# A change to a kernel

A Trainium2 kernel in raw Bass. Each change is traced through the code before it is run; then its result is given, and at the end why.

## The inputs

From the reference program:

~~~python
kernel_name = 'mk_adj_preln_d2_adj_r2_4b2689'
~~~

The reference program's inputs, by name, type and shape:

~~~text
x: float32 [4096, 128]
adj: float32 [4096, 4096]
L0_gnn_kernel: float32 [128, 128]
L0_gnn_bias: float32 [128]
L0_gnn_beta: float32 [4096]
L1_gnn_W_msg: float32 [128, 128]
L1_gnn_b_msg: float32 [128]
L1_gnn_W_q: float32 [128, 128]
L1_gnn_W_k: float32 [128, 128]
L1_gnn_gate_bias: float32 []
L1_gnn_W_upd: float32 [256, 128]
L1_gnn_b_upd: float32 [128]
L1_gnn_ln_gamma: float32 [128]
L1_gnn_ln_beta: float32 [128]
~~~

## The kernel

This version passes the check below.

~~~python
import concourse.bass as bass
from concourse import mybir
from contextlib import ExitStack
P = 128
N = 4096
F = 128
CHUNKS = N // P
BLOCKS = 4
W = N // BLOCKS
HALF = 512
SUBS = HALF // P
PAIRS = CHUNKS // 2
RING = 4
SIG_RING = 2
HI_RING = 4
LO_RING = 2
LAG = 3
GROUP = 8
LO_BY_POOL = [1, 3, 4, 6, 7]
LO_BY_DVE = []
SPLIT_IN_GROUP = sorted(LO_BY_POOL + LO_BY_DVE)
HI_BY_DVE = [1, 4, 6]
NATIVE_IN_GROUP = [k for k in range(GROUP) if k not in SPLIT_IN_GROUP]
NS, NN = len(SPLIT_IN_GROUP), len(NATIVE_IN_GROUP)
SPLIT0 = [c for c in range(CHUNKS) if c % GROUP in SPLIT_IN_GROUP]
NATIVE0 = [c for c in range(CHUNKS) if c % GROUP in NATIVE_IN_GROUP]
NSPLIT = len(SPLIT0)
POOL0 = [c for c in SPLIT0 if c % GROUP in LO_BY_POOL]
DVE0 = [c for c in SPLIT0 if c % GROUP in LO_BY_DVE]
DVE1 = [c for c in range(CHUNKS) if c % GROUP in HI_BY_DVE]
ACT1 = [c for c in range(CHUNKS) if c not in DVE1]
LN_EPS = 1e-5
F32 = mybir.dt.float32
F32R = mybir.dt.float32r
ALU = mybir.AluOpType
ACT = mybir.ActivationFunctionType
class Slots:
    def __init__(self, start, project, residual, shift, relu, turn, turned, message, msg_copy, msg_lo,
                 msg_turn, m_hi, m_lo):
        self.start, self.project, self.residual, self.shift, self.relu = start, project, residual, shift, relu
        self.turn, self.turned, self.message, self.msg_copy, self.msg_lo = turn, turned, message, msg_copy, msg_lo
        self.msg_turn, self.m_hi, self.m_lo = msg_turn, m_hi, m_lo
IN_LAYER0 = Slots([1, 15], project=0, residual=3, shift=5, relu=5, turn=4, turned=7, message=6, msg_copy=9,
                  msg_lo=10, msg_turn=8, m_hi=11, m_lo=12)
IN_LAYER1 = Slots([1, 12], project=0, residual=1, shift=2, relu=3, turn=4, turned=5, message=6, msg_copy=7,
                  msg_lo=8, msg_turn=8, m_hi=9, m_lo=10)
FIN_START = [3, 13]
FIN_START_LAST = [0, 1]
(SL_UPDATE, SL_SUM, SL_FRELU, SL_FSTATS, SL_FSHIFT, SL_FNORM) = 1, 2, 3, 4, 6, 7
SL_Q, SL_Q_HI, SL_Q_LO = 24, 25, 26
def gnn_kernel(nc, x, adj_t, weights, rows, cols, out):
    ctx = ExitStack()
    with ctx:
        def sb(name, shape, dt=F32):
            return ctx.enter_context(nc.sbuf_tensor(name, shape, dt))
        def pb(name, shape):
            return ctx.enter_context(nc.psum_tensor(name, shape, F32))
        def sem(name):
            return ctx.enter_context(nc.semaphore(name))
        adj = sb("adj", [P, RING, 2, W])
        sig = sb("sig", [P, SIG_RING, W])
        tile_hi = sb("tile_hi", [P, HI_RING, W], F32R)
        tile_lo = sb("tile_lo", [P, LO_RING, W], F32R)
        h_f32 = sb("h_f32", [P, len(NATIVE0), F])
        HQ = max(2 * W, NSPLIT * F)
        hq_hi = sb("hq_hi", [P, HQ], F32R)
        hq_lo = sb("hq_lo", [P, HQ], F32R)
        x1 = sb("x1", [P, CHUNKS, F])
        u1 = sb("u1", [P, CHUNKS, F])
        msg_hi = sb("msg_hi", [P, CHUNKS, F], F32R)
        msg_lo = sb("msg_lo", [P, CHUNKS, F], F32R)
        msgt_hi = sb("msgt_hi", [P, N], F32R)
        msgt_lo = sb("msgt_lo", [P, N], F32R)
        deg_block = sig[:, 1, :]
        agg_sb = sb("agg_sb", [P, W])
        node_a = sb("node_a", [P, SUBS, F])
        node_b = sb("node_b", [P, HALF])
        msgt_f = sb("msgt_f", [P, HALF])
        node_c = sb("node_c", [P, HALF])
        fin_rows = [node_a[:, :, :], msgt_f[:, :].rearrange("p (a f) -> p a f", a=SUBS)]
        fin_out = [node_b[:, :], node_c[:, :]]
        w_sb = sb("w_sb", [P, 6, F])
        W0, WMSG, WU_H, WU_A, WQ_T, WK_T = (w_sb[:, k, :] for k in range(6))
        rows_sb = sb("rows_sb", [P, 4 * F + 1])
        BIAS0, B_UPD, GAMMA, BETA_LN = (rows_sb[:, k * F:(k + 1) * F] for k in range(4))
        GATE_BIAS = rows_sb[:, 4 * F:4 * F + 1]
        cols_sb = sb("cols_sb", [P, CHUNKS + 1])
        B_MSG = cols_sb[:, CHUNKS:CHUNKS + 1]
        g_hi = sb("g_hi", [P, F], F32R)
        g_lo = sb("g_lo", [P, F], F32R)
        ident = sb("ident", [P, P])
        ones = sb("ones", [P, 1])
        minus_half = sb("minus_half", [P, GROUP])
        eps = sb("eps", [P, GROUP])
        stats_sb = sb("stats_sb", [P, 2 * SUBS, 6])
        mean_var_sb = sb("mean_var_sb", [P, 2 * SUBS, 2])
        ve_sb = sb("ve_sb", [P, 3, 2 * SUBS])
        def ln_half(hb):
            rows_h = slice(hb * SUBS, (hb + 1) * SUBS)
            return (stats_sb[:, rows_h, :], mean_var_sb[:, rows_h, :], ve_sb[:, 0, rows_h], ve_sb[:, 1, rows_h],
                    ve_sb[:, 2, rows_h])
        def ln_group(g):
            room = agg_sb[:, 11 * GROUP * g:11 * GROUP * (g + 1)]
            return (room[:, 0:6 * GROUP].rearrange("p (k s) -> p k s", s=6),
                    room[:, 6 * GROUP:8 * GROUP].rearrange("p (k s) -> p k s", s=2),
                    room[:, 8 * GROUP:9 * GROUP], room[:, 9 * GROUP:10 * GROUP], room[:, 10 * GROUP:11 * GROUP])
        inv_deg = sb("inv_deg", [P, W // P])
        agg_ps = pb("agg_ps", [P, W])
        logit_ps = pb("logit_ps", [P, 2, W])
        deg_sum = logit_ps[:, :, :]
        scr = pb("scr", [P, W])
        SCR0, SCR1 = scr[:, 0:HALF], scr[:, HALF:W]
        x_landed = [sem(f"x_landed{g}") for g in range(CHUNKS // GROUP)]
        w_landed = sem("w_landed")
        rows_landed = sem("rows_landed")
        cols_landed = sem("cols_landed")
        adj_landed = [sem(f"adj_landed{r}") for r in range(RING)]
        consts_ready = sem("consts_ready")
        ident_zeroed = sem("ident_zeroed")
        ident_ready = sem("ident_ready")
        bn_done = sem("bn_done")
        stats_ready = sem("stats_ready")
        eps_added = sem("eps_added")
        rstd_ready = sem("rstd_ready")
        shift_ready = sem("shift_ready")
        h_ready = sem("h_ready")
        h_hi_ready = sem("h_hi_ready")
        h_lo_ready = sem("h_lo_ready")
        bias_added = sem("bias_added")
        g_ready = sem("g_ready")
        g_hi_ready = sem("g_hi_ready")
        g_lo_ready = sem("g_lo_ready")
        diagonal_set = sem("diagonal_set")
        deg_added = sem("deg_added")
        deg_done = sem("deg_done")
        adj_hi_ready = sem("adj_hi_ready")
        adj_lo_pool = sem("adj_lo_pool")
        adj_lo_dve = sem("adj_lo_dve")
        adj_used = sem("adj_used")
        sum_copied = sem("sum_copied")
        projected = sem("projected")
        inv_ready = sem("inv_ready")
        x1_ready = sem("x1_ready")
        h2_ready = sem("h2_ready")
        h2_turned = sem("h2_turned")
        h2t_ready = sem("h2t_ready")
        msgt_ready = sem("msgt_ready")
        msgt_copied = sem("msgt_copied")
        u1_ready = sem("u1_ready")
        msgt_split = sem("msgt_split")
        msg_turned = sem("msg_turned")
        msg_hi_ready = sem("msg_hi_ready")
        msg_split = sem("msg_split")
        q_ready = sem("q_ready")
        q_hi_ready = sem("q_hi_ready")
        q_lo_ready = sem("q_lo_ready")
        logit_ready = sem("logit_ready")
        sig_ready = sem("sig_ready")
        squared = sem("squared")
        gate_ready = sem("gate_ready")
        gate_hi_act = sem("gate_hi_act")
        gate_hi_dve = sem("gate_hi_dve")
        gate_lo_ready = sem("gate_lo_ready")
        gate_used = sem("gate_used")
        updated = sem("updated")
        summed = sem("summed")
        frelu_ready = sem("frelu_ready")
        norm_ready = sem("norm_ready")
        scaled = sem("scaled")
        out_stored = sem("out_stored")
        N_GROUPS = CHUNKS // GROUP
        HALVES = 2 * BLOCKS
        def sub(ap, e):
            return ap[:, e * P:(e + 1) * P]
        def half(ap, k):
            return ap[:, k * HALF:(k + 1) * HALF]
        def h_split(c, part):
            return part[:, SPLIT0.index(c) * F:(SPLIT0.index(c) + 1) * F]
        def half_nodes(ap, b, hb):
            return ap[:, bass.ds(b * (W // P) + hb * SUBS, SUBS), :]
        def half_cols(ap, b, hb):
            return ap[:, bass.ds(b * W + hb * HALF, HALF)]
        def pair_of(c):
            return (c // 2) % RING
        def landed(eng, layer, b, c):
            eng.wait_ge(adj_landed[pair_of(c)],
                        (b + layer * BLOCKS) * (16 * PAIRS // RING) + 16 * (c // 2 // RING + 1))
        def diagonal_ready(eng, b, c):
            landed(eng, 0, b, c)
            eng.wait_ge(diagonal_set, b * PAIRS + c // 2 + 1)
        def place_free(eng, b, s, ring, first):
            if s >= ring:
                eng.wait_ge(adj_used, b * CHUNKS + SPLIT0[s - ring] + 1)
            elif not first:
                eng.wait_ge(adj_used, (b - 1) * CHUNKS + SPLIT0[s - ring] + 1)
        def wait_adj_lo(eng, b, c):
            if c in POOL0:
                eng.wait_ge(adj_lo_pool, b * len(POOL0) + POOL0.index(c) + 1)
            else:
                eng.wait_ge(adj_lo_dve, b * len(DVE0) + DVE0.index(c) + 1)
        def wait_gate_hi(eng, b, c):
            if c in ACT1:
                eng.wait_ge(gate_hi_act, b * len(ACT1) + ACT1.index(c) + 1)
            else:
                eng.wait_ge(gate_hi_dve, b * len(DVE1) + DVE1.index(c) + 1)
        def prev(b, c, back, first):
            if first and c < back:
                return None
            return b * CHUNKS + (c - back + 1)
        block = ctx.enter_context(nc.Block())
        @block.sync
        def _(sp):
            def load(layer, b, p, first=False):
                done = b * CHUNKS + 2 * (p - RING) + 2
                if first and p < RING and layer == 1:
                    done += BLOCKS * CHUNKS
                if layer == 0 and not first:
                    done = sp.snap(done)
                if layer == 0 and (p >= RING or not first) or layer == 1 and first and p < RING:
                    sp.wait_ge(adj_used, done)
                    sp.wait_ge(deg_added, done)
                elif layer == 1:
                    sp.wait_ge(gate_lo_ready, done)
                src = adj_t[bass.ds(b, 1), p].rearrange("o p g i -> (o p) g i")
                sp.dma_start(adj[:, p % RING, :, :], src).then_inc(adj_landed[p % RING], 16)
            for p in range(PAIRS):
                for g in (2 * p, 2 * p + 1) if 2 * p < N_GROUPS else ():
                    sp.dma_start(x1[:, g * GROUP:(g + 1) * GROUP, :], x[g]).then_inc(x_landed[g], 16)
                load(0, 0, p, first=True)
            with sp.Fori(1, BLOCKS) as b:
                for p in range(PAIRS):
                    load(0, b, p)
            for p in range(PAIRS):
                load(1, 0, p, first=True)
            def store(b, hb):
                sp.wait_ge(scaled, 3 * (2 * b + hb + 1))
                dst = out[bass.ds(2 * b + hb, 1)].rearrange("o p n -> (o p) n")
                sp.dma_start(dst, fin_out[hb]).then_inc(out_stored, 16)
            with sp.Fori(1, BLOCKS) as b:
                for p in range(PAIRS):
                    load(1, b, p)
                    for hb in range(2):
                        if p == (FIN_START[hb] + SL_FNORM + 3) // 2 + RING:
                            store(b - 1, hb)
            for hb in range(2):
                store(BLOCKS - 1, hb)
            sp.wait_ge(out_stored, 16 * HALVES)
        @block.tensor
        def _(pe):
            def split_products(dst, w_hi, w_lo, m_hi, m_lo, start, stop, before_lo=None):
                for k, (wt, mv) in enumerate([(w_hi, m_hi), (w_lo, m_hi), (w_hi, m_lo)]):
                    if k == 2 and before_lo is not None:
                        before_lo()
                    for hf in range(2):
                        mm = pe.matmul(half(dst, hf), wt, mv(hf), start=start and k == 0, stop=stop and k == 2)
                return mm
            pe.wait_ge(w_landed, 16)
            pe.matmul(SCR0[:, 0:F], WQ_T, WK_T, start=True, stop=True).then_inc(g_ready, 1)
            def tile0(b, c, first):
                if first and c % GROUP == 0:
                    pe.wait_ge(h_ready, c // GROUP + 1)
                    pe.wait_ge(h_lo_ready, c // GROUP + 1)
                start, stop = c == 0, c == CHUNKS - 1
                if c in NATIVE0:
                    diagonal_ready(pe, b, c)
                    for hf in range(2):
                        if start and not first:
                            pe.wait_ge(sum_copied, 2 * (b - 1) + hf + 1)
                        mm = pe.matmul(half(agg_ps, hf), h_f32[:, NATIVE0.index(c), :],
                                       half(adj[:, pair_of(c), c % 2, :], hf), start=start, stop=stop)
                else:
                    s = SPLIT0.index(c)
                    if start and not first:
                        pe.wait_ge(sum_copied, 2 * b)
                    pe.wait_ge(adj_hi_ready, b * NSPLIT + s + 1)
                    mm = split_products(agg_ps, h_split(c, hq_hi), h_split(c, hq_lo),
                                        lambda hf: half(tile_hi[:, s % HI_RING, :], hf),
                                        lambda hf: half(tile_lo[:, s % LO_RING, :], hf), start, stop,
                                        lambda: wait_adj_lo(pe, b, c))
                mm.then_inc(adj_used, 1)
            def epilogue0(b, slot, sl):
                for hb in range(2):
                    at, r = slot - sl.start[hb], 2 * b + hb
                    if at == sl.project:
                        pe.wait_ge(sum_copied, 2 * b + 2)
                        if hb == 0:
                            pe.wait_ge(deg_done, b + 1)
                        if not (isinstance(b, int) and b == 0 and hb == 0):
                            pe.wait_ge(msg_split, r)
                            pe.wait_ge(msgt_copied, 2 * r)
                        else:
                            pe.wait_ge(g_lo_ready, 1)
                        if hb == 0:
                            for e in range(W // P):
                                pe.matmul(SCR1[:, e:e + 1], sub(deg_block, e), ones[:, 0:1], start=True, stop=True)
                        for e in range(SUBS):
                            mm = pe.matmul(sub(SCR0, e), sub(agg_sb, hb * SUBS + e), W0, start=True, stop=True)
                        mm.then_inc(projected, 1)
                    if at == sl.turn:
                        pe.wait_ge(h2_ready, r + 1)
                        for e in range(SUBS):
                            mm = pe.transpose(sub(SCR0, e), node_a[:, e, :], ident[:, :])
                        mm.then_inc(h2_turned, 1)
                    if at == sl.message:
                        pe.wait_ge(h2t_ready, r + 1)
                        pe.matmul(SCR1, WMSG, node_b[:, :], start=True, stop=True).then_inc(msgt_ready, 1)
                        for e in range(SUBS):
                            mm = pe.matmul(sub(SCR0, e), sub(node_b, e), WU_H, start=True, stop=True)
                        mm.then_inc(msgt_ready, 1)
                    if at == sl.msg_turn:
                        pe.wait_ge(u1_ready, r + 1)
                        pe.wait_ge(msgt_copied, 2 * (r + 1))
                        for e in range(SUBS):
                            mm = pe.transpose(sub(SCR0, e), sub(msgt_f, e), ident[:, :])
                        mm.then_inc(msg_turned, 1)
            def query(b_next):
                for k, (wt, mv) in enumerate([(g_hi, msgt_hi), (g_lo, msgt_hi), (g_hi, msgt_lo)]):
                    for hf in range(2):
                        mm = pe.matmul(half(scr, hf), wt[:, :], half_cols(mv, b_next, hf), start=k == 0, stop=k == 2)
                mm.then_inc(q_ready, 1)
            def logits(b, c, first):
                if c == 0:
                    pe.wait_ge(q_lo_ready, b + 1)
                if first and c in (0, 24, 28):
                    pe.wait_ge(msgt_split, HALVES if c == 28 else HALVES - 1 if c == 24 else HALVES - 2)
                free = prev(b, c, 2, first)
                if free is not None:
                    pe.wait_ge(sig_ready, free)
                par = b % 2
                split_products(logit_ps[:, c % 2, :], sub(msgt_hi, c), sub(msgt_lo, c),
                               lambda hf: half_cols(hq_hi, par, hf),
                               lambda hf: half_cols(hq_lo, par, hf), True, True).then_inc(logit_ready, 1)
            def aggregate(b, c, first):
                t = b * CHUNKS + c
                if c == 0:
                    pe.wait_ge(sum_copied, 2 * (BLOCKS + b))
                if first and c in (0, 24, 28):
                    pe.wait_ge(msg_split, HALVES if c == 28 else HALVES - 1 if c == 24 else HALVES - 2)
                wait_gate_hi(pe, b, c)
                split_products(agg_ps, msg_hi[:, c, :], msg_lo[:, c, :],
                               lambda hf: half(tile_hi[:, c % HI_RING, :], hf),
                               lambda hf: half(tile_lo[:, c % LO_RING, :], hf), c == 0, c == CHUNKS - 1,
                               lambda: pe.wait_ge(gate_lo_ready, t + 1)).then_inc(gate_used, 1)
            def epilogue1(b, slot, start=FIN_START):
                for hb in range(2):
                    at, r = slot - start[hb], 2 * b + hb
                    if at == SL_UPDATE:
                        pe.wait_ge(sum_copied, 2 * (BLOCKS + b + 1))
                        pe.wait_ge(q_lo_ready, b + 2)
                        for e in range(SUBS):
                            mm = pe.matmul(sub(half(scr, hb), e), sub(agg_sb, hb * SUBS + e), WU_A, start=True, stop=True)
                        mm.then_inc(updated, 1)
            for c in range(CHUNKS):
                tile0(0, c, True)
            pe.wait_ge(ident_ready, 1)
            with pe.Fori(1, BLOCKS) as b:
                for c in range(CHUNKS):
                    tile0(b, c, False)
                    epilogue0(b - 1, c, IN_LAYER0)
            pe.wait_ge(msg_split, HALVES - 2)
            query(0)
            for c in range(CHUNKS):
                logits(0, c, True)
                if c >= LAG:
                    aggregate(0, c - LAG, True)
                epilogue0(BLOCKS - 1, c, IN_LAYER1)
                if c == SL_Q:
                    pe.wait_ge(msg_split, HALVES)
                    query(1)
            with pe.Fori(1, BLOCKS) as b:
                for c in range(CHUNKS):
                    logits(b, c, False)
                    if c >= LAG:
                        aggregate(b, c - LAG, False)
                    else:
                        aggregate(b - 1, CHUNKS - LAG + c, False)
                    epilogue1(b - 1, c)
                    if c == SL_Q:
                        pe.wait_ge(summed, 2 * b)
                        query((b + 1) % BLOCKS)
            for c in range(CHUNKS - LAG, CHUNKS):
                aggregate(BLOCKS - 1, c, False)
            for slot in range(SL_FNORM + 2):
                epilogue1(BLOCKS - 1, slot, FIN_START_LAST)
        @block.scalar
        def _(act):
            act.dma_start(rows_sb[:, :], rows.partition_broadcast(P)).then_inc(rows_landed, 16)
            act.dma_start(cols_sb[:, :], cols).then_inc(cols_landed, 16)
            act.dma_start(w_sb[:, :, :], weights).then_inc(w_landed, 16)
            def h_group(g):
                _, _, _, rstd, shift = ln_group(g)
                act.wait_ge(shift_ready, g + 1)
                for k in range(GROUP):
                    c = g * GROUP + k
                    dst = (h_f32[:, NATIVE0.index(c), :] if c in NATIVE0
                           else u1[:, g * NS + SPLIT_IN_GROUP.index(k), :])
                    i = act.activation(dst, x1[:, c, :], ACT.Relu, bias=shift[:, k:k + 1], scale=rstd[:, k:k + 1])
                i.then_inc(h_ready, 1)
                act.wait_ge(h_ready, g + 1)
                act.activation(hq_hi[:, g * NS * F:(g + 1) * NS * F],
                               u1[:, g * NS:(g + 1) * NS, :].rearrange("p a f -> p (a f)"),
                               ACT.Copy).then_inc(h_hi_ready, 1)
            def adj_hi(b, c, first):
                s = SPLIT0.index(c)
                diagonal_ready(act, b, c)
                place_free(act, b, s, HI_RING, first)
                act.activation(tile_hi[:, s % HI_RING, :], adj[:, pair_of(c), c % 2, :],
                               ACT.Copy).then_inc(adj_hi_ready, 1)
            def copy_sums(done, count, halves=(0, 1)):
                act.wait_ge(done, count)
                for hf in halves:
                    act.activation(half(agg_sb, hf), half(agg_ps, hf), ACT.Copy).then_inc(sum_copied, 1)
            def epilogue0(b, slot, sl):
                for hb in range(2):
                    at, r = slot - sl.start[hb], 2 * b + hb
                    if at == sl.relu:
                        act.wait_ge(shift_ready, N_GROUPS + r + 1)
                        _, _, _, rstd, shift = ln_half(hb)
                        for e in range(SUBS):
                            i = act.activation(node_a[:, e, :], x1[:, bass.ds(b * (W // P) + hb * SUBS + e, 1), :],
                                               ACT.Relu, bias=shift[:, e:e + 1], scale=rstd[:, e:e + 1])
                        i.then_inc(h2_ready, 1)
                    if at == sl.turned:
                        act.wait_ge(h2_turned, r + 1)
                        act.activation(node_b[:, :], SCR0, ACT.Copy).then_inc(h2t_ready, 1)
                    if at == sl.msg_copy:
                        act.wait_ge(msgt_ready, 2 * r + 1)
                        act.activation(msgt_f[:, :], SCR1, ACT.Identity, bias=B_MSG).then_inc(msgt_copied, 1)
                        act.activation(half_cols(msgt_hi, b, hb), SCR1, ACT.Identity,
                                       bias=B_MSG).then_inc(msgt_copied, 1)
                    if at == sl.m_hi:
                        act.wait_ge(msg_turned, r + 1)
                        act.activation(half_nodes(msg_hi, b, hb),
                                       SCR0.rearrange("p (a f) -> p a f", a=SUBS), ACT.Copy).then_inc(msg_hi_ready, 1)
            def q_hi(b_next):
                act.wait_ge(q_ready, b_next + 1)
                act.activation(hq_hi[:, bass.ds((b_next % 2) * W, W)], scr[:, :], ACT.Copy).then_inc(q_hi_ready, 1)
            def square(b, c):
                landed(act, 1, b, c)
                pair = adj[:, pair_of(c), :, :]
                act.activation(pair, pair, ACT.Square).then_inc(squared, 1)
            def sigmoid(b, c, first):
                act.wait_ge(logit_ready, b * CHUNKS + c + 1)
                free = prev(b, c, SIG_RING, first)
                if free is not None:
                    act.wait_ge(gate_ready, free)
                if first and c == 1:
                    act.wait_ge(projected, HALVES - 1)
                act.activation(sig[:, c % SIG_RING, :], logit_ps[:, c % 2, :], ACT.Sigmoid,
                               bias=GATE_BIAS, scale=float(F) ** -0.5).then_inc(sig_ready, 1)
            def gate_hi(b, c, first=False):
                act.wait_ge(gate_ready, b * CHUNKS + c + 1)
                free = prev(b, c, HI_RING, first)
                if free is not None:
                    act.wait_ge(gate_used, free)
                act.activation(tile_hi[:, c % HI_RING, :], adj[:, pair_of(c), c % 2, :],
                               ACT.Copy).then_inc(gate_hi_act, 1)
            def epilogue1(b, slot, start=FIN_START):
                for hb in range(2):
                    at, r = slot - start[hb], 2 * b + hb
                    if at == SL_FRELU:
                        act.wait_ge(summed, r + 1)
                        act.activation(fin_rows[hb], fin_rows[hb], ACT.Relu).then_inc(frelu_ready, 1)
                    if at == SL_FNORM:
                        act.wait_ge(shift_ready, N_GROUPS + HALVES + r + 1)
                        _, _, _, rstd, shift = ln_half(hb)
                        for e in range(SUBS):
                            i = act.activation(sub(fin_out[hb], e), fin_rows[hb][:, e, :], ACT.Identity,
                                               bias=shift[:, e:e + 1], scale=rstd[:, e:e + 1])
                        i.then_inc(norm_ready, 1)
            h_group(0)
            for c in range(CHUNKS):
                if c in (2, 8, 16):
                    h_group(c // 8 + 1)
                if c == 5:
                    act.wait_ge(g_ready, 1)
                    act.activation(g_hi[:, :], SCR0[:, 0:F], ACT.Copy).then_inc(g_hi_ready, 1)
                if c in SPLIT0:
                    adj_hi(0, c, True)
            with act.Fori(1, BLOCKS) as b:
                for c in range(CHUNKS):
                    if c in SPLIT0:
                        adj_hi(b, c, False)
                    if c == 0:
                        copy_sums(adj_used, b * CHUNKS)
                    epilogue0(b - 1, c, IN_LAYER0)
            copy_sums(adj_used, BLOCKS * CHUNKS)
            act.wait_ge(rows_landed, 16)
            q_hi(0)
            square(0, 0)
            for c in range(CHUNKS):
                sigmoid(0, c, True)
                if c - 1 in ACT1:
                    gate_hi(0, c - 1, True)
                if c % 2 == 0 and c + 2 < CHUNKS:
                    square(0, c + 2)
                epilogue0(BLOCKS - 1, c, IN_LAYER1)
                if c == SL_Q_HI:
                    q_hi(1)
            with act.Fori(1, BLOCKS) as b:
                for c in range(CHUNKS):
                    if c == 0:
                        square(b, 0)
                    sigmoid(b, c, False)
                    if c - 1 in ACT1:
                        gate_hi(b, c - 1)
                    if c == 0 and CHUNKS - 1 in ACT1:
                        gate_hi(b - 1, CHUNKS - 1)
                    if c == LAG - 1:
                        copy_sums(gate_used, b * CHUNKS)
                    if c % 2 == 0 and c + 2 < CHUNKS:
                        square(b, c + 2)
                    epilogue1(b - 1, c)
                    if c == SL_Q_HI:
                        q_hi(b + 1)
                    if c == CHUNKS - 2:
                        act.wait_ge(out_stored, 32 * b)
            if CHUNKS - 1 in ACT1:
                gate_hi(BLOCKS - 1, CHUNKS - 1)
            copy_sums(gate_used, BLOCKS * CHUNKS)
            for slot in range(SL_FNORM + 2):
                epilogue1(BLOCKS - 1, slot, FIN_START_LAST)
        @block.vector
        def _(dve):
            dve.memset(ones[:, :], 1.0).then_inc(consts_ready, 1)
            dve.memset(minus_half[:, :], -0.5).then_inc(consts_ready, 1)
            dve.memset(eps[:, :], LN_EPS).then_inc(consts_ready, 1)
            def partial_stats(parts, ln):
                for k, part in enumerate(parts):
                    i = dve.bn_stats(ln[0][:, k, :], part)
                i.then_inc(bn_done, 1)
            def whole_stats(rows_n, ln):
                for k in range(rows_n):
                    i = dve.bn_aggr(ln[1][:, k, :], ln[0][:, k, :])
                i.then_inc(stats_ready, 1)
            def layer_stats(parts, n, ln):
                partial_stats(parts, ln)
                dve.wait_ge(bn_done, n + 1)
                whole_stats(len(parts), ln)
            def layer_shift(n, ln):
                dve.wait_ge(rstd_ready, n + 1)
                dve.scalar_tensor_tensor(out=ln[4], in0=ln[1][:, :, 0], scalar=-1.0,
                                         in1=ln[3], op0=ALU.mult, op1=ALU.mult).then_inc(shift_ready, 1)
            def x_stats(g):
                dve.wait_ge(x_landed[g], 16)
                layer_stats([x1[:, g * GROUP + k, :] for k in range(GROUP)], g, ln_group(g))
            def h_lo(g):
                dve.wait_ge(h_hi_ready, g + 1)
                cols_g = slice(g * NS * F, (g + 1) * NS * F)
                dve.tensor_tensor(hq_lo[:, cols_g], u1[:, g * NS:(g + 1) * NS, :].rearrange("p a f -> p (a f)"),
                                  hq_hi[:, cols_g].bitcast(F32), ALU.subtract).then_inc(h_lo_ready, 1)
            def set_diagonal(b, p):
                landed(dve, 0, b, 2 * p)
                if p // (W // P // 2) != b:
                    dve.sem_inc(diagonal_set, 1)
                    return
                for c in (2 * p, 2 * p + 1):
                    at = sub(adj[:, pair_of(c), c % 2, :], c % (W // P))
                    i = dve.scalar_tensor_tensor(out=at, in0=ident[:, :], scalar=cols_sb[:, c:c + 1], in1=at,
                                                 op0=ALU.mult, op1=ALU.add)
                i.then_inc(diagonal_set, 1)
                dve.wait_ge(diagonal_set, b * PAIRS + p + 1)
            def add_degrees(b, p):
                here = adj[:, p % RING, :, :]
                if p == 1:
                    if b:
                        dve.wait_ge(deg_done, b)
                    dve.tensor_tensor(deg_sum, adj[:, 0, :, :], here, ALU.add).then_inc(deg_added, 4)
                elif 1 < p < PAIRS - 1:
                    dve.wait_ge(deg_added, b * CHUNKS + 2 * p)
                    dve.tensor_tensor(deg_sum, deg_sum, here, ALU.add).then_inc(deg_added, 2)
                elif p == PAIRS - 1:
                    if b > 0:
                        dve.wait_ge(projected, 2 * b - 1)
                    dve.wait_ge(deg_added, (b + 1) * CHUNKS - 2)
                    dve.tensor_tensor(deg_block, deg_sum[:, 0, :], here[:, 0, :], ALU.add).then_inc(deg_added, 1)
                    dve.wait_ge(deg_added, (b + 1) * CHUNKS - 1)
                    dve.tensor_tensor(deg_block, deg_block, here[:, 1, :], ALU.add).then_inc(deg_added, 1)
                    dve.wait_ge(deg_added, (b + 1) * CHUNKS)
                    dve.tensor_tensor(deg_block, deg_sum[:, 1, :], deg_block, ALU.add).then_inc(deg_done, 1)
            def adj_lo(b, c):
                s = SPLIT0.index(c)
                dve.wait_ge(adj_hi_ready, b * NSPLIT + s + 1)
                place_free(dve, b, s, LO_RING, b == 0)
                dve.tensor_tensor(tile_lo[:, s % LO_RING, :], adj[:, pair_of(c), c % 2, :],
                                  tile_hi[:, s % HI_RING, :].bitcast(F32), ALU.subtract).then_inc(adj_lo_dve, 1)
            def epilogue0(b, slot, sl):
                for hb in range(2):
                    at, r = slot - sl.start[hb], 2 * b + hb
                    if at == sl.residual:
                        dve.wait_ge(projected, r + 1)
                        if hb == 0:
                            dve.reciprocal(inv_deg[:, :], SCR1[:, 0:W // P]).then_inc(inv_ready, 1)
                            dve.wait_ge(inv_ready, b + 1)
                            if b == 0:
                                dve.wait_ge(bias_added, N_GROUPS)
                        for e in range(SUBS):
                            c = b * (W // P) + hb * SUBS + e
                            i = dve.scalar_tensor_tensor(
                                out=x1[:, c, :], in0=sub(SCR0, e), scalar=inv_deg[:, hb * SUBS + e:hb * SUBS + e + 1],
                                in1=x1[:, c, :], op0=ALU.mult, op1=ALU.add)
                        i.then_inc(x1_ready, 1)
                        dve.wait_ge(x1_ready, r + 1)
                        layer_stats([x1[:, b * (W // P) + hb * SUBS + e, :] for e in range(SUBS)], N_GROUPS + r,
                                    ln_half(hb))
                    if at == sl.shift:
                        layer_shift(N_GROUPS + r, ln_half(hb))
                    if at == sl.msg_copy:
                        dve.wait_ge(msgt_ready, 2 * r + 2)
                        dve.tensor_tensor(half_nodes(u1, b, hb), SCR0.rearrange("p (a f) -> p a f", a=SUBS),
                                          B_UPD.unsqueeze(1).broadcast_to([P, SUBS, F]), ALU.add).then_inc(u1_ready, 1)
                    if at == sl.msg_lo:
                        dve.wait_ge(msgt_copied, 2 * (r + 1))
                        dve.tensor_tensor(half_cols(msgt_lo, b, hb), msgt_f[:, :],
                                          half_cols(msgt_hi, b, hb).bitcast(F32), ALU.subtract).then_inc(msgt_split, 1)
                    if at == sl.m_lo:
                        dve.wait_ge(msg_hi_ready, r + 1)
                        dve.tensor_tensor(half_nodes(msg_lo, b, hb), SCR0.rearrange("p (a f) -> p a f", a=SUBS),
                                          half_nodes(msg_hi, b, hb).bitcast(F32), ALU.subtract).then_inc(msg_split, 1)
            def q_lo(b_next):
                dve.wait_ge(q_hi_ready, b_next + 1)
                at = bass.ds((b_next % 2) * W, W)
                dve.tensor_tensor(hq_lo[:, at], scr[:, :], hq_hi[:, at].bitcast(F32),
                                  ALU.subtract).then_inc(q_lo_ready, 1)
            def gates(b, c):
                t = b * CHUNKS + c
                dve.wait_ge(squared, b * PAIRS + c // 2 + 1)
                dve.wait_ge(sig_ready, t + 1)
                g = adj[:, pair_of(c), c % 2, :]
                dve.tensor_tensor(g, g, sig[:, c % SIG_RING, :], ALU.mult).then_inc(gate_ready, 1)
            def stats_wait(b, slot):
                for hb in range(2):
                    if slot == FIN_START[hb] + SL_FSTATS + 1:
                        dve.wait_ge(bn_done, N_GROUPS + HALVES + 2 * b + hb + 1)
            def gate_hi(b, c, first=False):
                dve.wait_ge(gate_ready, b * CHUNKS + c + 1)
                free = prev(b, c, HI_RING, first)
                if free is not None:
                    dve.wait_ge(gate_used, free)
                dve.tensor_copy(tile_hi[:, c % HI_RING, :], adj[:, pair_of(c), c % 2, :]).then_inc(gate_hi_dve, 1)
            def gate_lo(b, c, first=False):
                wait_gate_hi(dve, b, c)
                free = prev(b, c, LO_RING, first)
                if free is not None:
                    dve.wait_ge(gate_used, free)
                dve.tensor_tensor(tile_lo[:, c % LO_RING, :], adj[:, pair_of(c), c % 2, :],
                                  tile_hi[:, c % HI_RING, :].bitcast(F32), ALU.subtract).then_inc(gate_lo_ready, 1)
            def epilogue1(b, slot, start=FIN_START):
                for hb in range(2):
                    at, r = slot - start[hb], 2 * b + hb
                    if at == SL_SUM:
                        dve.wait_ge(updated, r + 1)
                        dve.tensor_tensor(fin_rows[hb], half(scr, hb).rearrange("p (a f) -> p a f", a=SUBS),
                                          half_nodes(u1, b, hb), ALU.add).then_inc(summed, 1)
                    if at == SL_FSTATS:
                        dve.wait_ge(frelu_ready, r + 1)
                        partial_stats([fin_rows[hb][:, e, :] for e in range(SUBS)], ln_half(hb))
                        if isinstance(b, int):
                            dve.wait_ge(bn_done, N_GROUPS + HALVES + r + 1)
                            whole_stats(SUBS, ln_half(hb))
                    if at == SL_FSTATS + 1 and not isinstance(b, int):
                        whole_stats(SUBS, ln_half(hb))
                    if at == SL_FSHIFT:
                        layer_shift(N_GROUPS + HALVES + r, ln_half(hb))
            x_stats(0)
            x_stats(1)
            layer_shift(0, ln_group(0))
            dve.wait_ge(cols_landed, 16)
            dve.wait_ge(ident_ready, 1)
            x_stats(2)
            layer_shift(1, ln_group(1))
            set_diagonal(0, 0)
            x_stats(3)
            layer_shift(2, ln_group(2))
            h_lo(0)
            for b in range(BLOCKS):
                for c in range(CHUNKS):
                    if c % 2 == 0:
                        if b or c:
                            set_diagonal(b, c // 2)
                        add_degrees(b, c // 2)
                    if b == 0 and c == 2:
                        layer_shift(3, ln_group(3))
                    if b == 0 and c in (5, 11, 17):
                        h_lo(c // 6 + 1)
                    if b == 0 and c == 6:
                        dve.wait_ge(g_hi_ready, 1)
                        dve.tensor_tensor(g_lo[:, :], SCR0[:, 0:F], g_hi[:, :].bitcast(F32),
                                          ALU.subtract).then_inc(g_lo_ready, 1)
                    if c - 1 in DVE0:
                        adj_lo(b, c - 1)
                    if b:
                        epilogue0(b - 1, c, IN_LAYER0)
            q_lo(0)
            for c in range(CHUNKS):
                gates(0, c)
                if c >= 1:
                    gate_lo(0, c - 1, True)
                if c in DVE1:
                    gate_hi(0, c, True)
                epilogue0(BLOCKS - 1, c, IN_LAYER1)
                if c == SL_Q_LO:
                    q_lo(1)
            with dve.Fori(1, BLOCKS) as b:
                for c in range(CHUNKS):
                    stats_wait(b - 1, c)
                    gates(b, c)
                    if c >= 1:
                        gate_lo(b, c - 1)
                    else:
                        gate_lo(b - 1, CHUNKS - 1)
                    if c in DVE1:
                        gate_hi(b, c)
                    epilogue1(b - 1, c)
                    if c == SL_Q_LO:
                        q_lo(b + 1)
            gate_lo(BLOCKS - 1, CHUNKS - 1)
            for slot in range(SL_FNORM + 2):
                epilogue1(BLOCKS - 1, slot, FIN_START_LAST)
        @block.gpsimd
        def _(pool):
            pool.memset(ident[:, :], 0.0).then_inc(ident_zeroed, 1)
            pool.wait_ge(ident_zeroed, 1)
            pool.affine_select(out=ident[:, :], in_=ident[:, :], compare_op=ALU.not_equal, fill=1.0, base=0,
                               pattern=[[-1, P]], channel_multiplier=1).then_inc(ident_ready, 1)
            pool.wait_ge(consts_ready, 3)
            def inv_std(n, ln):
                rows_n = ln[2].shape[1]
                pool.wait_ge(stats_ready, n + 1)
                pool.tensor_tensor(ln[2], ln[1][:, :, 1], eps[:, 0:rows_n], ALU.add).then_inc(eps_added, 1)
                pool.wait_ge(eps_added, n + 1)
                pool.tensor_tensor(ln[3], ln[2], minus_half[:, 0:rows_n], ALU.pow).then_inc(rstd_ready, 1)
            def adj_lo(b, c, first):
                s = SPLIT0.index(c)
                pool.wait_ge(adj_hi_ready, b * NSPLIT + s + 1)
                place_free(pool, b, s, LO_RING, first)
                pool.tensor_tensor(tile_lo[:, s % LO_RING, :], adj[:, pair_of(c), c % 2, :],
                                   tile_hi[:, s % HI_RING, :].bitcast(F32), ALU.subtract).then_inc(adj_lo_pool, 1)
            for g in range(N_GROUPS):
                inv_std(g, ln_group(g))
            for c in range(CHUNKS):
                if c in POOL0:
                    adj_lo(0, c, True)
                if c % GROUP == GROUP - 1:
                    g = c // GROUP
                    pool.wait_ge(rows_landed, 16)
                    pool.wait_ge(h_ready, g + 1)
                    here = x1[:, g * GROUP:(g + 1) * GROUP, :]
                    pool.tensor_tensor(here, here, BIAS0.unsqueeze(1).broadcast_to([P, GROUP, F]),
                                       ALU.add).then_inc(bias_added, 1)
            with pool.Fori(1, BLOCKS) as b:
                for c in range(CHUNKS):
                    if c in POOL0:
                        adj_lo(b, c, False)
                    for hb in range(2):
                        if c == IN_LAYER0.start[hb] + IN_LAYER0.residual:
                            inv_std(N_GROUPS + 2 * (b - 1) + hb, ln_half(hb))
            for hb in range(2):
                inv_std(N_GROUPS + 2 * (BLOCKS - 1) + hb, ln_half(hb))
            def output_step(step, y, other, r):
                pool.tensor_tensor(y, y, other, [ALU.mult, ALU.add, ALU.add][step]).then_inc(scaled, 1)
                if step < 2:
                    pool.wait_ge(scaled, 3 * r + step + 1)
            with pool.Fori(0, BLOCKS) as b:
                for hb in range(2):
                    r = 2 * b + hb
                    inv_std(N_GROUPS + HALVES + r, ln_half(hb))
                    y = fin_out[hb].rearrange("p (a f) -> p a f", a=SUBS)
                    pool.wait_ge(norm_ready, r + 1)
                    output_step(0, y, GAMMA.unsqueeze(1).broadcast_to([P, SUBS, F]), r)
                    output_step(1, y, BETA_LN.unsqueeze(1).broadcast_to([P, SUBS, F]), r)
                    output_step(2, y, half_nodes(x1, b, hb), r)
def kernel(x, adj, L0_gnn_kernel, L0_gnn_bias, L0_gnn_beta, L1_gnn_W_msg, L1_gnn_b_msg, L1_gnn_W_q, L1_gnn_W_k,
           L1_gnn_gate_bias, L1_gnn_W_upd, L1_gnn_b_upd, L1_gnn_ln_gamma, L1_gnn_ln_beta):
    import numpy as _np
    import concourse.bacc as _bacc
    from concourse import mybir as _mybir
    from concourse.bass_utils import run_bass_kernel_spmd as _run
    a = _np.asarray
    groups = CHUNKS // GROUP
    arrays = {
        "in_x": a(x).reshape(groups, GROUP, P, F).transpose(0, 2, 1, 3),
        "in_adj_t": a(adj).reshape(BLOCKS, W, PAIRS, 2, P).transpose(0, 2, 4, 3, 1),
        "in_weights": _np.stack([a(L0_gnn_kernel), a(L1_gnn_W_msg), a(L1_gnn_W_upd)[:F], a(L1_gnn_W_upd)[F:],
                                 a(L1_gnn_W_q).T, a(L1_gnn_W_k).T], axis=1),
        "in_rows": _np.concatenate([a(L0_gnn_bias), a(L1_gnn_b_upd), a(L1_gnn_ln_gamma), a(L1_gnn_ln_beta),
                                    a(L1_gnn_gate_bias).reshape(1)]),
        "in_cols": _np.concatenate([a(L0_gnn_beta).reshape(CHUNKS, P).T, a(L1_gnn_b_msg).reshape(P, 1)], axis=1),
    }
    arrays = {k: _np.ascontiguousarray(v) for k, v in arrays.items()}
    nc = _bacc.Bacc("TRN2", target_bir_lowering=False, num_devices=1)
    args = [nc.dram_tensor(k, v.shape, _mybir.dt.from_np(v.dtype), kind="ExternalInput").ap()
            for k, v in arrays.items()]
    out = nc.dram_tensor("out_0", (2 * BLOCKS, P, HALF), _mybir.dt.float32, kind="ExternalOutput").ap()
    gnn_kernel(nc, *args, out)
    got = _run(nc, [arrays], core_ids=[0]).results[0]["out_0"]
    return got.reshape(2 * BLOCKS, P, SUBS, F).transpose(0, 2, 1, 3).reshape(N, F)
~~~

## The check

Each version is built for the chip and then run in the instruction-level simulator with its race detector on. The run must end, and the outputs must be finite and agree with the reference within bounds. A version can fail by a data race, a semaphore race, a deadlock, NaN or inf, wrong values, a read of memory that it has not written, or a refusal by the build. The simulator fills memory that was never written with NaN and refuses most reads of bytes that still belong to an earlier tile.

## Change 1, to the kernel above

~~~diff
--- before.py
+++ after.py
@@ -42,8 +42,8 @@
         self.msg_turn, self.m_hi, self.m_lo = msg_turn, m_hi, m_lo
 IN_LAYER0 = Slots([1, 15], project=0, residual=3, shift=5, relu=5, turn=4, turned=7, message=6, msg_copy=9,
                   msg_lo=10, msg_turn=8, m_hi=11, m_lo=12)
-IN_LAYER1 = Slots([1, 12], project=0, residual=1, shift=2, relu=3, turn=4, turned=5, message=6, msg_copy=7,
-                  msg_lo=8, msg_turn=8, m_hi=9, m_lo=10)
+IN_LAYER1 = Slots([1, 12], project=0, residual=1, shift=2, relu=2, turn=4, turned=4, message=6, msg_copy=6,
+                  msg_lo=7, msg_turn=8, m_hi=8, m_lo=9)
 FIN_START = [3, 13]
 FIN_START_LAST = [0, 1]
 (SL_UPDATE, SL_SUM, SL_FRELU, SL_FSTATS, SL_FSHIFT, SL_FNORM) = 1, 2, 3, 4, 6, 7
@@ -166,6 +166,7 @@
         summed = sem("summed")
         frelu_ready = sem("frelu_ready")
         norm_ready = sem("norm_ready")
+        residual_ready = sem("residual_ready")
         scaled = sem("scaled")
         out_stored = sem("out_stored")
         N_GROUPS = CHUNKS // GROUP
@@ -223,9 +224,9 @@
                     sp.wait_ge(gate_lo_ready, done)
                 src = adj_t[bass.ds(b, 1), p].rearrange("o p g i -> (o p) g i")
                 sp.dma_start(adj[:, p % RING, :, :], src).then_inc(adj_landed[p % RING], 16)
+            for g in range(N_GROUPS):
+                sp.dma_start(x1[:, g * GROUP:(g + 1) * GROUP, :], x[g]).then_inc(x_landed[g], 16)
             for p in range(PAIRS):
-                for g in (2 * p, 2 * p + 1) if 2 * p < N_GROUPS else ():
-                    sp.dma_start(x1[:, g * GROUP:(g + 1) * GROUP, :], x[g]).then_inc(x_landed[g], 16)
                 load(0, 0, p, first=True)
             with sp.Fori(1, BLOCKS) as b:
                 for p in range(PAIRS):
@@ -233,14 +234,14 @@
             for p in range(PAIRS):
                 load(1, 0, p, first=True)
             def store(b, hb):
-                sp.wait_ge(scaled, 3 * (2 * b + hb + 1))
+                sp.wait_ge(scaled, 2 * (2 * b + hb + 1))
                 dst = out[bass.ds(2 * b + hb, 1)].rearrange("o p n -> (o p) n")
                 sp.dma_start(dst, fin_out[hb]).then_inc(out_stored, 16)
             with sp.Fori(1, BLOCKS) as b:
                 for p in range(PAIRS):
                     load(1, b, p)
                     for hb in range(2):
-                        if p == (FIN_START[hb] + SL_FNORM + 3) // 2 + RING:
+                        if p == (FIN_START[hb] + SL_FNORM + 2) // 2 + RING:
                             store(b - 1, hb)
             for hb in range(2):
                 store(BLOCKS - 1, hb)
@@ -259,6 +260,7 @@
             def tile0(b, c, first):
                 if first and c % GROUP == 0:
                     pe.wait_ge(h_ready, c // GROUP + 1)
+                if first and c % GROUP == SPLIT_IN_GROUP[0]:
                     pe.wait_ge(h_lo_ready, c // GROUP + 1)
                 start, stop = c == 0, c == CHUNKS - 1
                 if c in NATIVE0:
@@ -320,7 +322,9 @@
                 mm.then_inc(q_ready, 1)
             def logits(b, c, first):
                 if c == 0:
-                    pe.wait_ge(q_lo_ready, b + 1)
+                    if first:
+                        pe.wait_ge(deg_done, BLOCKS)
+                    pe.wait_ge(q_hi_ready, b + 1)
                 if first and c in (0, 24, 28):
                     pe.wait_ge(msgt_split, HALVES if c == 28 else HALVES - 1 if c == 24 else HALVES - 2)
                 free = prev(b, c, 2, first)
@@ -329,7 +333,8 @@
                 par = b % 2
                 split_products(logit_ps[:, c % 2, :], sub(msgt_hi, c), sub(msgt_lo, c),
                                lambda hf: half_cols(hq_hi, par, hf),
-                               lambda hf: half_cols(hq_lo, par, hf), True, True).then_inc(logit_ready, 1)
+                               lambda hf: half_cols(hq_lo, par, hf), True, True,
+                               (lambda: pe.wait_ge(q_lo_ready, b + 1)) if c == 0 else None).then_inc(logit_ready, 1)
             def aggregate(b, c, first):
                 t = b * CHUNKS + c
                 if c == 0:
@@ -670,9 +675,9 @@
             x_stats(2)
             layer_shift(1, ln_group(1))
             set_diagonal(0, 0)
+            h_lo(0)
             x_stats(3)
             layer_shift(2, ln_group(2))
-            h_lo(0)
             for b in range(BLOCKS):
                 for c in range(CHUNKS):
                     if c % 2 == 0:
@@ -717,6 +722,14 @@
             gate_lo(BLOCKS - 1, CHUNKS - 1)
             for slot in range(SL_FNORM + 2):
                 epilogue1(BLOCKS - 1, slot, FIN_START_LAST)
+            for hb in range(2):
+                r = 2 * (BLOCKS - 1) + hb
+                y = fin_out[hb].rearrange("p (a f) -> p a f", a=SUBS)
+                dve.wait_ge(norm_ready, r + 1)
+                dve.tensor_tensor(y, y, GAMMA.unsqueeze(1).broadcast_to([P, SUBS, F]), ALU.mult).then_inc(scaled, 1)
+                dve.wait_ge(scaled, 2 * r + 1)
+                dve.wait_ge(residual_ready, N_GROUPS)
+                dve.tensor_tensor(y, y, half_nodes(x1, BLOCKS - 1, hb), ALU.add).then_inc(scaled, 1)
         @block.gpsimd
         def _(pool):
             pool.memset(ident[:, :], 0.0).then_inc(ident_zeroed, 1)
@@ -757,19 +770,24 @@
                             inv_std(N_GROUPS + 2 * (b - 1) + hb, ln_half(hb))
             for hb in range(2):
                 inv_std(N_GROUPS + 2 * (BLOCKS - 1) + hb, ln_half(hb))
-            def output_step(step, y, other, r):
-                pool.tensor_tensor(y, y, other, [ALU.mult, ALU.add, ALU.add][step]).then_inc(scaled, 1)
-                if step < 2:
-                    pool.wait_ge(scaled, 3 * r + step + 1)
-            with pool.Fori(0, BLOCKS) as b:
+            pool.wait_ge(h2_ready, HALVES)
+            for g in range(N_GROUPS):
+                here = x1[:, g * GROUP:(g + 1) * GROUP, :]
+                pool.tensor_tensor(here, here, BETA_LN.unsqueeze(1).broadcast_to([P, GROUP, F]),
+                                   ALU.add).then_inc(residual_ready, 1)
+            pool.wait_ge(residual_ready, N_GROUPS)
+            with pool.Fori(0, BLOCKS - 1) as b:
                 for hb in range(2):
                     r = 2 * b + hb
                     inv_std(N_GROUPS + HALVES + r, ln_half(hb))
                     y = fin_out[hb].rearrange("p (a f) -> p a f", a=SUBS)
                     pool.wait_ge(norm_ready, r + 1)
-                    output_step(0, y, GAMMA.unsqueeze(1).broadcast_to([P, SUBS, F]), r)
-                    output_step(1, y, BETA_LN.unsqueeze(1).broadcast_to([P, SUBS, F]), r)
-                    output_step(2, y, half_nodes(x1, b, hb), r)
+                    pool.tensor_tensor(y, y, GAMMA.unsqueeze(1).broadcast_to([P, SUBS, F]),
+                                       ALU.mult).then_inc(scaled, 1)
+                    pool.wait_ge(scaled, 2 * r + 1)
+                    pool.tensor_tensor(y, y, half_nodes(x1, b, hb), ALU.add).then_inc(scaled, 1)
+            for hb in range(2):
+                inv_std(N_GROUPS + HALVES + 2 * (BLOCKS - 1) + hb, ln_half(hb))
 def kernel(x, adj, L0_gnn_kernel, L0_gnn_bias, L0_gnn_beta, L1_gnn_W_msg, L1_gnn_b_msg, L1_gnn_W_q, L1_gnn_W_k,
            L1_gnn_gate_bias, L1_gnn_W_upd, L1_gnn_b_upd, L1_gnn_ln_gamma, L1_gnn_ln_beta):
     import numpy as _np
~~~

### Trace

1. The diff, hunk by hunk.
 - `IN_LAYER1`: relu 3→2, turned 5→4, msg_copy 7→6, msg_lo 8→7, m_hi 9→8, m_lo 10→9. Touches node_a, node_b, SCR0, SCR1, msgt_*, msg_*.
 - New semaphore `residual_ready`.
 - SP: the four x loads go ahead of the adjacency loads. `store` waits 2 per half instead of 3, and its slot constant goes +3→+2.
 - PE `tile0`: the `h_lo_ready` wait moves from c%8==0 to c%8==1.
 - PE `logits`: at c==0 it waits `deg_done` (first) and `q_hi_ready`; `q_lo_ready` moves before the third product.
 - DVE: `h_lo(0)` goes ahead of `x_stats(3)`. A new tail scales and adds halves 6 and 7.
 - Pool: adds BETA_LN into x1, loops over blocks 0..2 with two steps per half, then runs two bare `inv_std`.

2. Slots, hb=0 (start 1). At c=3 DVE runs `layer_shift` and ACT waits `shift_ready`. Could DVE need ACT past that wait? DVE at c=3 needs `gates(3)` (sigmoid 3, issued before ACT's epilogue) and `gate_lo(2)`. The latter needs ACT `gate_hi(2)`, also before the epilogue, and `gate_used` 1 from PE `aggregate(0)` in slot 3. It closes. At c=5 ACT `turned` waits for PE `turn` in slot 5. PE needs sigmoid(3), `gate_lo(2)` and h2_ready from ACT slot 3, all earlier. At c=7 `msg_copy` waits for PE `message`, which needs sigmoid(5), `gate_lo(4)` from DVE slot 5 and h2t_ready from slot 5. DVE slot 7 needs sigmoid(7), which precedes ACT's epilogue, and `aggregate(4)`, which precedes PE's. At c=9 `m_hi` waits `msg_turned`; PE needs `gate_lo(6)` from DVE slot 7 and u1_ready/msgt_copied from slot 7. At c=8 and c=10 DVE waits for ACT slots 7 and 9. No cycle.

3. hb=1 (start 12): relu c=14, turned 16, msg_copy 18, m_hi 20, m_lo 21. PE slot 18 needs `gate_lo(15)`, done by DVE in slot 16 after ACT `gate_hi(15)` in slot 16. PE `project` at c=12 needs msg_split 7, from DVE slot 10. PE `query(1)` at c=24 needs msg_split 8, from slot 21. No cycle.

4. Do the earlier slots expose the scratch banks? The guards are unchanged. `turn` overwrites SCR0 after h2_ready, which follows shift, stats and x1_ready, so DVE's read is over. `message` waits h2t_ready. `msg_turn` waits u1_ready and msgt_copied. The next project waits `msg_split` r and msgt_copied 2r. ACT reads SCR1 while PE or DVE is on SCR0: different 2 KiB banks, which is what the Trainium skill's PSUM page asks for.

5. Loads. The x loads have a semaphore per group and no waits, so order is free. Store slots: (3+7+2)//2+4=10 and (13+7+2)//2+4=15. The former constants gave 13//2+4=10 and 23//2+4=15, so nothing moves.

6. `tile0`. SPLIT_IN_GROUP[0] is 1 and chunk 0 of each group is native, reading only `h_f32` under h_ready. The first reader of hq_hi or hq_lo is c%8==1, which now carries the wait. `h_lo` itself waits h_hi_ready, so both parts are covered.

7. `h_lo(0)` earlier: it waits h_hi_ready 1, from ACT `h_group(0)`, which needs shift_ready 1. `layer_shift(0)` is already issued, and its rstd needs only Pool `inv_std(0)`. ACT's next steps use diagonal 1 and shift 2, both already issued. No wait reaches back to x_stats(3).

8. `logits` at c==0. What did the old q_lo wait protect? First, logit_ps, which aliases `deg_sum`: the last DVE reader increments deg_done, and `wait_ge(deg_done, BLOCKS)` is exactly its fourth increment. Second, hq_lo: in `split_products` only k==2 reads `m_lo`, and `before_lo` runs at k==2. k=0 and k=1 use hq_hi, under q_hi_ready b+1. msgt_lo is under the msgt_split wait. Third, scr: `project` at c=1 overwrites what `q_lo(0)` reads, but PE passed q_lo_ready 1 in logits(0,0). In later blocks bank reuse is still guarded by `sig_ready` at 32b−1. The lambda is called within the same iteration, so its `b` is right.

9. Pool's addition into x1. Who still needs the old x1? The DVE residual writes and bn_stats reads of half 7 precede its shift; the ACT relu reads end with h2_ready 8. Pool waits `h2_ready, HALVES`. That completes at ACT slot 14 of the first layer-1 block, and nothing before it needs Pool beyond the two `inv_std` already issued ahead of the wait. After it x1 is read only in final adds. Four groups of eight chunks cover all 32, and the broadcast form is that of the bias add. rows_landed was waited on Pool earlier. The engine page warns that Pool instructions are no barrier between cores; here each core handles its own partitions, and `residual_ready` 4 is waited on anyway.

10. Counts of `scaled`. Pool: b=0..2, two per half, 12 in all; its wait is 2r+1, from 1 to 11. DVE: r=6 waits 13 and ends at 14; r=7 waits 15 and ends at 16. SP waits 2,4,...,12, then 14 and 16. All match.

11. Two engines now increment `scaled`. Could DVE's increment 13 arrive while Pool's 12th is open, letting SP store early? DVE first waits norm_ready 7. ACT reaches that norm after the b=3 trip, whose `act.wait_ge(out_stored, 32 * b)` needs 96, meaning all six earlier stores. The sixth was issued only after SP saw scaled 12. So Pool's last increment and SP's wait both precede DVE's increment. The same chain frees node_b and node_c before ACT writes halves 6 and 7.

12. DVE tail data. GAMMA reached DVE through bias_added and norm_ready, both after rows_landed. The in-place multiply is separated from the add by the wait at 2r+1. x1 is covered by residual_ready. Multiply, then adding (x1+beta), equals the former value up to rounding. Operands are SBUF fp32 of shape [128,4,128], legal for VectorE; all buffers span from partition 0, so quadrants agree.

13. Tail liveness. DVE issues both `layer_shift` (slots 6 and 7) before the tail, needing rstd 19 and 20. Pool gives these by the two trailing `inv_std`, n=18 and 19, following n=17 in order. ACT norms in slots 7 and 8 need only those shifts. Pool's last loop half needs norm_ready 6, which ACT gives in the b=3 trip. SP at p=15 needs gate_lo 32b+24, reached before ACT's c=30 wait. No cycle.

14. Weighing. The riskiest new access is the shared `scaled` semaphore, together with DVE's writes to fin_out; ACT's `out_stored` wait of 96 before norm 7 closes it. Next is the earlier logits over `deg_sum`, closed by `deg_done, BLOCKS`. No fault found; the forecast is a pass.

Verdict before the run: it passes the check (chance of passing: 90 in 100).

### Result

The version passed the check.

## Why change 1 passed

A near version failed with a data race:

~~~text
PsumBankConflict: PSUM bank conflict (core 0): PE WRITE(logit_ps) and the earlier DVE READ(logit_ps) both use PSUM bank 2, partitions 0-31, and nothing orders them: the earlier instruction is DVE instruction #273 and engine PE is only synchronized with DVE instructions through #272.
Prior Instruction I-3823 : DVE TensorTensor wait:S[deg_added]>=126 out=[dt.float32@sig_set+1024:[[2048, 128], [1, 1024]]] in=[dt.float32@logit_ps_set:[[2048, 128], [1, 1024]], dt.float32@adj_set+6144:[[8192, 128], [1, 1024]]] op=AluOpType.add  update:S[deg_added]++1
[cut]
~~~

From that version to this one (the hunks that bear on the fault; 4 others are left out):

~~~diff
--- before.py
+++ after.py
@@ -324,4 +323,6 @@
             def logits(b, c, first):
                 if c == 0:
+                    if first:
+                        pe.wait_ge(deg_done, BLOCKS)
                     pe.wait_ge(q_hi_ready, b + 1)
                 if first and c in (0, 24, 28):
~~~

The easiest place to break is `logits(0, 0, True)`. `deg_sum` is `logit_ps[:, :, :]`, so the first logits overwrite PSUM that DVE's last degree additions still read. Before the change, `pe.wait_ge(q_lo_ready, b + 1)` stood ahead of all three products. `q_lo(0)` comes after those additions on DVE, so it covered them too. The change waits only for `q_hi_ready` first, which ACT raises, and defers `q_lo_ready` to the third product. The new `pe.wait_ge(deg_done, BLOCKS)` replaces the lost cover: `deg_done` rises once per block, on the last of the three additions in `p == PAIRS - 1`, so 4 means all reads of both halves of `logit_ps` are over.

The near version lacked that wait. Its message names a PE write of `logit_ps` against DVE #273, which waits `deg_added` >= 126. That is `(b + 1) * CHUNKS - 2` with b=3: the addition of `deg_sum[:, 0, :]` into `deg_block`, at `sig_set+1024`. PE was synchronized only through #272. The PE instruction id is not printed; it is likely the first product of `logits(0, 0, True)`. The rule comes from the message, and the PSUM page supports it: two engines on one bank and quadrant must be ordered. The four other differing hunks are not printed, and whether they would fail alone is not run.

The trace in hindsight. The forecast was right. Step 8 decided it: it asked what the old `q_lo_ready` wait protected, found the `deg_sum` alias, and closed it with `deg_done` at its fourth increment. Recounted: store slots 10 and 15, `scaled` 12 from Pool then 14 and 16, `out_stored` 96 for six stores, `rstd_ready` 19 and 20, `sig_ready` 32b−1 all agree with the code. The result settles, for the simulator, the doubts on deadlock from the earlier slots, on the shared `scaled` semaphore and on the early `h_lo(0)`. It settles nothing about a chip. No step rested on left-out lines.

To carry over. When a wait on one engine's later result is moved or swapped for another engine's, list every buffer the old wait covered through queue order, including aliased PSUM views such as `deg_sum` over `logit_ps`, and check that each is still covered by a wait before the first read or write that the old wait protected.
